# Conditioned modulation, feed-forward layers and top-2 low-rank expert routing with residual

A Trainium2 kernel in Tile, and a series of changes to it. Each change is traced through the code, then its result is given.

The kernel walks `NB` = 4 blocks of 1024 tokens, each held as four 128-row feature chunks in two halves of 512 tokens. For each block the chunks are scaled and shifted by a condition vector and per-batch sums, then a ReLU layer, an output layer, six gated low-rank experts and a residual follow. TensorE runs the large products in a Strassen-like form over sums of blocks, accumulating into the six single-bank slots of `ps_p`; VectorE and GpSimd make the sums, and VectorE and ScalarE empty the banks. The next block's modulation is a list of steps in `behind`, which `fill` pops from the front between the current block's products. Semaphores generated from the recorded accesses order the engines, and each pool tag reuses its slots once the earlier tile's accesses are done.

## The inputs

The reference program's inputs, by name, type and shape:

~~~text
x: float32 [64, 64, 512]
cond_1024: float32 [64, 256]
L0_cond_W3: float32 [256, 512]
L0_cond_b3: float32 [512]
L0_cond_W2: float32 [512, 512]
L0_cond_b2: float32 [512]
L0_ffn_W_base: float32 [512, 512]
L0_ffn_b_base: float32 [512]
L0_ffn_A_s: float32 [512, 16]
L0_ffn_B_s: float32 [16, 512]
L0_ffn_A_r: float32 [6, 512, 16]
L0_ffn_B_r: float32 [6, 16, 512]
L0_ffn_W_router: float32 [512, 6]
L0_ffn_b_router: float32 [6]
~~~

## The kernel

This version passes the check below. Parts that the changes do not touch are left out, as marked.

~~~python
from contextlib import ExitStack
from types import SimpleNamespace
import concourse.bass as bass
import concourse.tile as tile
from concourse import mybir
from concourse.bass import ts
from concourse.masks import make_identity
from concourse._compat import with_exitstack
F32 = mybir.dt.float32
AF = mybir.ActivationFunctionType
ALU = mybir.AluOpType
AX = mybir.AxisListType
PSUM = bass.MemoryType.PSUM
P = 128
B, N, D, Q = 64, 64, 512, 256
E, R, TOP_K = 6, 16, 2
T = B * N
TB = 512
NB = T // (2 * TB)
BB = 2 * TB // N
NH = N // 2
NS = TB // P
NC = D // P
KH = NC // 2
DH = D // 2
NQ = Q // P
CHUNKS = (0, 2, 1, 3)
R2 = TB // 2
G = E + 1
GR = G * R
HC = GR + E
GB = GR + 1
@with_exitstack
def adaln_ffn(ctx: ExitStack, tc: tile.TileContext, xa, x0, x1, head, w3, w2, wb, a, bcat, bb, br, outT):
    nc = tc.nc
    const = ctx.enter_context(tc.tile_pool(name="const", bufs=1))
    xpool = ctx.enter_context(tc.tile_pool(name="x", bufs=3))
    mid = ctx.enter_context(tc.tile_pool(name="mid", bufs=1))
    tmp = ctx.enter_context(tc.tile_pool(name="tmp", bufs=1))
    small = ctx.enter_context(tc.tile_pool(name="small", bufs=1))
    ps_p = ctx.enter_context(tc.tile_pool(name="ps_p", bufs=6, space=PSUM))
    ps_h = ctx.enter_context(tc.tile_pool(name="ps_h", bufs=1, space=PSUM))
    xs, vs, ss = {}, {}, {}
    pair_tags = ("u", "u22", "u21", "u12")
    def temps(name):
        return {n: tmp.tile([P, KH, TB], F32, tag=n, name=f"{n}_{name}") for n in pair_tags}
    def load_x(k):
        xs[k] = xpool.tile([P, NC, 2, TB], F32, tag="x", name=f"x_{k}")
        for c in CHUNKS:
            nc.sync.dma_start(xs[k][:, c].rearrange("p h t -> p (h t)"), x1[k, c])
    def first_rows(c):
        return xs[0][:, c].rearrange("p (g h n) -> p g h n", g=2 if c else 4, h=2)
    def loaded(src, shape, name):
        t = const.tile(shape, F32, tag=name, name=name)
        nc.sync.dma_start(t, src)
        return t
    def load_weight(src, name):
        t = const.tile([P, NC, D], F32, tag=name, name=name)
        for c in range(NC):
            nc.sync.dma_start(t[:, c, :], src[ts(c, P), :])
        return t
    NH0 = NQ * B + 2 * NC
    head_sb = const.tile([P, NH0 + NQ * P], F32, tag="head_sb", name="head_sb")
    cond_sb = head_sb[:, : NQ * B].rearrange("p (c b) -> p c b", c=NQ)
    b3_sb, b2_sb = (head_sb[:, NQ * B + n * NC : NQ * B + (n + 1) * NC] for n in range(2))
    w3_sb = const.tile([P, NC - 1, NQ, P], F32, tag="w3_sb", name="w3_sb")
    w3_of = [head_sb[:, NH0:].rearrange("p (c f) -> p c f", c=NQ)] + [w3_sb[:, f] for f in range(NC - 1)]
    w2_sb = const.tile([P, NC, D], F32, tag="w2_sb", name="w2_sb")
    xs[0] = xpool.tile([P, NC, 2 * TB], F32, tag="x", name="x_0")
    ones = nc.const_aps.tensor(1.0, (P, TB), mybir.dt.bfloat16)
    scratch = const.tile([P, 1], F32, tag="scratch", name="scratch")
    def load_x0(c, g):
        nc.sync.dma_start(xs[0][:, c, ts(g, TB)], x0[2 * c + g - 1])
    def load_xa(n):
        nc.sync.dma_start(xs[0][:, 0, ts(n, TB // 2)], xa[n])
    def load_w2(c):
        nc.sync.dma_start(w2_sb[:, c, :], w2[ts(c, P), :])
# ... lines 78 to 91 left out
    bcat_sb = const.tile([GB, D], F32, tag="bcat_sb", name="bcat_sb")
# ... lines 93 to 95 left out
    ident = const.tile([P, P], F32, tag="ident", name="ident")
    make_identity(nc, ident)
    tri = const.tile([P, E, E], F32, tag="tri", name="tri")
# ... lines 99 to 101 left out
    def weight_sums(w, name):
        b11, b12 = w[:, :KH, :DH], w[:, :KH, DH:]
        b21, b22 = w[:, KH:, :DH], w[:, KH:, DH:]
        all_t = const.tile([P, 4, KH, DH], F32, tag=name, name=name)
        t = [all_t[:, i] for i in range(4)]
        steps = [
            lambda: nc.vector.tensor_tensor(t[0], b12, b11, ALU.subtract),
            lambda: nc.vector.tensor_tensor(t[1], b22, t[0], ALU.subtract),
            lambda: nc.vector.tensor_tensor(t[2], b22, b12, ALU.subtract),
            lambda: nc.vector.tensor_tensor(t[3], b21, t[1], ALU.subtract),
        ]
        return {1: b11, 2: b21, 3: b22, 4: t[3], 5: t[0], 6: t[1], 7: t[2], "sums": all_t}, steps
    def inner_weight_side(it, b, engine=nc.vector):
        return [
            lambda: engine.tensor_tensor(it[:, 0], b(0, 1), b(0, 0), ALU.subtract),
            lambda: engine.tensor_tensor(it[:, 1], b(1, 1), it[:, 0], ALU.subtract),
            lambda: engine.tensor_tensor(it[:, 2], b(1, 1), b(0, 1), ALU.subtract),
            lambda: engine.tensor_tensor(it[:, 3], b(1, 0), it[:, 1], ALU.subtract),
        ]
    def inner_weights(w, t, groups):
        low = w.rearrange("p (o k) m -> p o k m", k=KH)
        place, steps = {}, []
        for it, outer, engine in groups:
            if outer == (1, 2):
                b = lambda c, m: low[:, :, c, ts(m, P)]
            elif outer == (3,):
                b = lambda c, m: t[3][:, c, ts(m, P)].unsqueeze(1)
            else:
                step = 3 // (len(outer) - 1)
                b = lambda c, m, step=step: t["sums"][:, ::step, c, ts(m, P)]
            place.update((o, (it, n)) for n, o in enumerate(outer))
            steps.append(inner_weight_side(it, b, engine))
        def side(o, n):
            b = {1: t[o][:, 0, :P], 2: t[o][:, 1, :P], 3: t[o][:, 1, P:]}
            it, i = place[o]
            return b[n] if n in b else it[:, {5: 0, 6: 1, 7: 2, 4: 3}[n], i]
        return side, steps
    def product(ps, i, j, w, s, start=True):
        for c in range(KH):
            nc.tensor.matmul(
                ps, w[i][:, c, ts(j, P)], s[i][:, c, :], start=start and c == 0, stop=c == KH - 1,
                skip_group_check=True,
            )
    q_sb = const.tile([P, NC, B], F32, tag="q_sb", name="q_sb")
    def idle(n):
        p = ps_p.tile([P, TB], F32, tag="pp", name="idle")
        for _ in range(n):
            nc.tensor.matmul(p, ones[:, :P], ones, start=True, stop=True)
    def embed(fs, name):
        pq = ps_h.tile([P, len(fs), B], F32, tag="ph", name=name)
        for n, f in enumerate(fs):
            for c in range(NQ):
                nc.tensor.matmul(
                    pq[:, n], w3_of[f][:, c], cond_sb[:, c, :], start=(c == 0), stop=(c == NQ - 1)
                )
        for n, f in enumerate(fs):
            nc.scalar.activation(q_sb[:, f, :], pq[:, n], AF.Relu, bias=b3_sb[:, f : f + 1])
    def modulate(k):
        vs[k] = v = xs[k]
        vsum = small.tile([P, NC, BB], F32, tag="vsum", name=f"vsum_{k}")
        nq = small.tile([P, NC, BB], F32, tag="nq", name=f"nq_{k}")
        def sums(c, half):
            bs = ts(half, BB // 2)
            xc = v[:, c].rearrange("p h (b n) -> p b h n", n=NH)[:, bs]
            q = q_sb[:, c, ts(k, BB)]
            if half == 0 and c == CHUNKS[0]:
                nc.vector.tensor_scalar(nq, q_sb[:, :, ts(k, BB)], float(N), None, ALU.mult)
            nc.vector.tensor_reduce(vsum[:, c, bs], xc, AX.XY, ALU.add)
            nc.vector.tensor_tensor(vsum[:, c, bs], vsum[:, c, bs], q[:, bs], ALU.mult)
        def batch(c, b):
            x = v[:, c, :, ts(b, NH)]
            nc.scalar.activation(x, x, AF.Identity, bias=vsum[:, c, b : b + 1], scale=nq[:, c, b : b + 1])
        return ({c: [lambda c=c, n=n: sums(c, n) for n in range(2)] for c in CHUNKS},
                {c: [lambda c=c, b=b: batch(c, b) for b in range(BB)] for c in CHUNKS})
    def batches_of(c, lo, hi):
        x = first_rows(c)
        n = BB // x.shape[1]
        x = x[:, lo // n, :, lo % n * NH : (lo % n + hi - lo) * NH]
        return x.rearrange("p h (b n) -> p h b n", n=NH)
    def batch_sums(vsum, c, lo, hi):
        n = min(hi - lo, BB // first_rows(c).shape[1])
        for b in range(lo, hi, n):
            xc = batches_of(c, b, b + n).rearrange("p h b n -> p b h n")
            nc.vector.tensor_reduce(vsum[:, c, b : b + n], xc, AX.XY, ALU.add)
    def modulate_group(v, vsum, c, lo, hi):
        nb = hi - lo
        batch_sums(vsum, c, lo, hi)
        xc = batches_of(c, lo, hi)
        vc = v[:, c, :, lo * NH : hi * NH].rearrange("p h (b n) -> p h b n", n=NH)
        sc = vsum[:, c, lo:hi]
        for h in range(2):
            nc.vector.scalar_tensor_tensor(
                vc[:, h], xc[:, h], float(N), sc.unsqueeze(2).to_broadcast([P, nb, NH]), ALU.mult, ALU.add
            )
        q = q_sb[:, c, lo:hi].unsqueeze(1).unsqueeze(3).to_broadcast([P, 2, nb, NH])
        nc.vector.tensor_tensor(vc, vc, q, ALU.mult)
    def modulate_scalar(v, vsum, nq, c, lo, hi):
        batch_sums(vsum, c, lo, hi)
        nc.vector.tensor_scalar(nq[:, c, lo:hi], q_sb[:, c, lo:hi], float(N), None, ALU.mult)
        nc.vector.tensor_tensor(vsum[:, c, lo:hi], vsum[:, c, lo:hi], q_sb[:, c, lo:hi], ALU.mult)
        for b in range(lo, hi):
            nc.scalar.activation(
                v[:, c, :, ts(b, NH)], batches_of(c, b, b + 1)[:, :, 0], AF.Identity,
                bias=vsum[:, c, b : b + 1], scale=nq[:, c, b : b + 1],
            )
    def row_sums(a, name, cols=slice(0, TB)):
        all_s = mid.tile([P, 4, KH, TB], F32, tag=name, name=name)
        s = [all_s[:, i, :, cols] for i in range(4)]
        a11, a12, a21, a22 = a[:, :KH, 0, cols], a[:, KH:, 0, cols], a[:, :KH, 1, cols], a[:, KH:, 1, cols]
        def steps(c=slice(0, KH), fourth=nc.vector):
            return [
                lambda: nc.vector.tensor_tensor(s[0][:, c], a21[:, c], a22[:, c], ALU.add),
                lambda: nc.vector.tensor_tensor(s[1][:, c], s[0][:, c], a11[:, c], ALU.subtract),
                lambda: nc.vector.tensor_tensor(s[2][:, c], a11[:, c], a21[:, c], ALU.subtract),
                lambda: fourth.tensor_tensor(s[3][:, c], a12[:, c], s[1][:, c], ALU.subtract),
            ]
        return {1: a11, 2: a12, 3: s[3], 4: a22, 5: s[0], 6: s[1], 7: s[2], "sums": all_s}, steps
    behind = []
    def fill(n):
        for _ in range(min(n, len(behind))):
            for step in behind.pop(0):
                step()
    def prepare(k, also=()):
        if k == NB:
            return
        sums, batches = modulate(k)
        made = []
        def row_step(c, n):
            if not made:
                ss[k], row_steps = row_sums(vs[k], "s")
                made.extend(row_steps(slice(c, c + 1)) for c in range(KH))
            made[c][n]()
        early, late = ([lambda c=c, n=n: row_step(c, n) for n in range(4)] for c in range(KH))
        c0, c1, c2, c3 = CHUNKS
        pairs = [batches[c][b : b + 2] for c in CHUNKS for b in range(0, BB, 2)]
        for places, steps in (((4, 4 if k == 1 else 5), sums[c1]), ((16, 16), sums[c2]), ((19, 20), sums[c3]),
                              ((25, 27, 29, 31), early)):
            for n, step in zip(places, steps):
                pairs[n].insert(0, step)
        for n, step in enumerate(also):
            pairs[n if n < 4 else 12 + n].append(step)
        behind.extend([step] for step in sums[c0])
        behind.extend(pairs)
        behind.extend([step] for step in late + prepare_inner(k))
    def inner_row_steps(to, a, engine=nc.vector):
        return [
            lambda: engine.tensor_tensor(to(0), a(0, 1), a(1, 1), ALU.add),
            lambda: engine.tensor_tensor(to(1), to(0), a(0, 0), ALU.subtract),
            lambda: engine.tensor_tensor(to(2), a(0, 0), a(0, 1), ALU.subtract),
            lambda: engine.tensor_tensor(to(3), a(1, 0), to(1), ALU.subtract),
        ]
    def prepare_inner(k):
        s = {}
        def places():
            s["sums"] = mid.tile([P, 4, 4, R2], F32, tag="inner_s", name=f"inner_s_{k}")
            s["first"] = mid.tile([P, 4, 1, R2], F32, tag="inner_s1", name=f"inner_s1_{k}")
        def late_places():
            s["two"] = mid.tile([P, 4, 1, R2], F32, tag="inner_s1", name=f"inner_two_{k}")
            late = mid.tile([P, 4, KH, TB], F32, tag="sy", name=f"inner_late_{k}").rearrange("p n k t -> p (n k t)")
            s["four"] = late[:, : 4 * R2].rearrange("p (n o t) -> p n o t", n=4, o=1)
            s["e3"] = late[:, 4 * R2 : 8 * R2].rearrange("p (j t) -> p j t", j=KH)
        steps = lambda g, a, engine=nc.vector: inner_row_steps(lambda n: s[g][:, n], a, engine)
        of = lambda h: lambda c, r: vs[k][:, KH + c, h, ts(r, R2)].unsqueeze(1)
        where = {1: ("first", 0), 2: ("two", 0), 4: ("four", 0), 5: ("sums", 0), 6: ("sums", 1), 7: ("sums", 2),
                 3: ("sums", 3)}
        def side(o, n):
            a = ss[k][o]
            direct = {1: a[:, 0, :R2], 2: a[:, 1, :R2], 4: a[:, 1, R2:]}
            if n in direct:
                return direct[n]
            g, i = where[o]
            return s[g][:, {5: 0, 6: 1, 7: 2, 3: 3}[n], i]
        inner[k] = dict(s=side, e3=lambda: s["e3"], places=late_places,
                        late=steps("two", of(0), nc.gpsimd) + steps("four", of(1), nc.gpsimd))
        first = steps("first", lambda c, r: vs[k][:, c, 0, ts(r, R2)].unsqueeze(1))
        first.insert(0, places)
        return first + steps("sums", lambda c, r: ss[k]["sums"][:, :, c, ts(r, R2)])
    def relu(y, f, h, src, cols=slice(0, TB)):
        nc.scalar.activation(y[:, f, h, cols], src, AF.Relu, bias=b2_sb[:, f : f + 1])
    def first_mixed(y):
        vs[0] = v = xpool.tile([P, NC, 2, TB], F32, tag="x", name="v_0")
        vsum = small.tile([P, NC, BB], F32, tag="vsum", name="vsum_0")
        nq = small.tile([P, NC, BB], F32, tag="nq", name="nq_0")
        half, cols = BB // 2, BB // 2 * NH
        other = slice(cols, TB)
        s, s_steps = row_sums(v, "s", other)
        def part(p, c, f, lo, hi):
            nc.tensor.matmul(
                p[:, :, lo * NH : hi * NH], w2_sb[:, c, ts(f, P)], v[:, c, :, lo * NH : hi * NH],
                start=(c == 0 and lo == 0), stop=(c == NC - 1), skip_group_check=True,
            )
        def without_sums(c):
            for j in range(KH):
                nc.tensor.matmul(
                    px[:, j], w2_sb[:, c, ts(j, P)], v[:, c, 0, other],
                    start=(c == 0 and j == 0), stop=(c % KH == KH - 1),
                    skip_group_check=True,
                )
# ... lines 300 to 302 left out
        p0 = [ps_p.tile([P, 2, cols], F32, tag="pp", name=f"py_{f}") for f in range(NC)]
        px = ps_p.tile([P, KH, cols], F32, tag="pp", name="yx_0")
        p1 = mid.tile([P, 4, 1, R2], F32, tag="inner_s1", name="p1_0").rearrange("p n o t -> p (n o t)")
        p1 = p1[:, : KH * cols].rearrange("p (j t) -> p j t", j=KH)
        for c in range(NC):
            pieces = ((0, half // 2), (half // 2, half)) if c == 0 else ((0, half),)
            for lo, hi in pieces:
                modulate_group(v, vsum, c, lo, hi)
                for f in range(NC):
                    part(p0[f], c, f, lo, hi)
                if c == 0 and lo == 0:
                    embed(range(1, NC), "pq")
            if c > 0:
                modulate_scalar(v, vsum, nq, c - 1, half, BB)
            if c == KH:
                for n in range(KH):
                    without_sums(n)
        nc.scalar.copy(p1, px)
        modulate_scalar(v, vsum, nq, NC - 1, half, BB)
        for f in range(NC):
            nc.scalar.activation(y[:, f, :, :cols], p0[f], AF.Relu, bias=b2_sb[:, f : f + 1])
        for c in range(KH, NC):
            without_sums(c)
        load_x(2)
        for step in t2_steps + inner_steps[:4] + s_steps():
            step()
        prepare(1, tb_steps + inner_steps[4:])
        fill(1)
# ... lines 331 to 333 left out
        banks = [ps_p.tile([P, KH, cols], F32, tag="pp", name=f"y{n}_0") for n in "ywz"]
        for j in range(KH):
# ... lines 336 to 339 left out
            product(py, 6, j, t2, s, start=j == 0)
            nc.vector.tensor_tensor(u, py, p1[:, j], ALU.add)
            product(pw, 5, j, t2, s, start=j == 0)
            nc.vector.tensor_tensor(r, pw, u, ALU.add)
# ... lines 344 to 355 left out
    def first_inner(k, y):
        order = (1, 5, 6, 7, 2, 3, 4)
        prepare(k + 1)
        t_side, s_side = inner_t, inner[k]["s"]
        inner[k]["places"]()
        pairs, e3 = temps(k), inner[k]["e3"]()
        p1, p5, u, v7 = (pairs[n] for n in ("u", "u22", "u21", "u12"))
        plus = {1: None, 5: None, 6: p1, 7: u, 2: p1, 3: e3, 4: v7}
        out = {1: p1, 5: p5, 6: u, 7: v7, 2: p1, 3: e3, 4: v7}
        lo, hi = slice(0, TB // 2), slice(TB // 2, TB)
        bank = {}
        add = lambda o, a, b: nc.vector.tensor_tensor(o, a, b, ALU.add)
        def open_banks(t):
            for n in "ab":
                bank[n, t] = ps_p.tile([P, TB], F32, tag="pp", name=f"i{n}_{k}_{t}")
        def q(n, t):
            o = order[t]
            b, cols = {1: ("a", lo), 2: ("a", lo), 5: ("a", hi), 3: ("a", hi), 6: ("b", lo), 7: ("b", hi), 4: ("b", hi)}[n]
            nc.tensor.matmul(
                bank[b, t][:, cols], t_side(o, n), s_side(o, n), start=n == 1, stop=True,
                skip_group_check=True,
            )
        def seed_y(t):
            nc.scalar.copy(bank["b", t][:, lo], bank["a", t][:, lo])
        def seed_z(t):
            nc.scalar.copy(bank["b", t][:, hi], bank["b", t][:, lo])
        def take_w5(t):
            o = order[t]
            r, w5 = out[o][:, 1, hi], bank["a", t][:, hi]
            if plus[o] is None:
                nc.scalar.copy(r, w5)
            else:
                add(r, w5, plus[o][:, 1, hi])
        def take_u(t):
            o = order[t]
            c, y = out[o][:, 1, lo], bank["b", t][:, lo]
            if plus[o] is None:
                nc.scalar.copy(c, y)
            else:
                add(c, y, plus[o][:, 1, lo])
        def take_22(t):
            r = out[order[t]][:, 1, hi]
            add(r, bank["b", t][:, hi], r)
        def take_1(t):
            o = order[t]
            a, c, e = bank["a", t], out[o], plus[o]
            if e is c:
                add(c[:, :, lo], a.rearrange("p (j t) -> p j t", j=KH), c[:, :, lo])
                return
            if e is None:
                nc.scalar.copy(c[:, 0, lo], a[:, lo])
            else:
                add(c[:, 0, lo], a[:, lo], e[:, 0, lo])
            add(c[:, 1, lo], a[:, hi], c[:, 1, lo])
        def take_21(t):
            o = order[t]
            c, z, e = out[o][:, 0, hi], bank["b", t][:, hi], plus[o]
            if e is None:
                nc.scalar.copy(c, z)
            else:
                add(c, z, e[:, 0, hi])
        def relus(c, f, h, cols=slice(0, TB), js=range(KH)):
            for j in js:
                relu(y, f + j, h, c[:, j, cols], cols)
# ... lines 420 to 427 left out
        q(6, 0)
        take_u(0)
        seed_z(0)
        q(3, 0)
        q(6, 1)
        take_u(1)
        seed_z(1)
        q(7, 0)
        take_22(0)
        q(2, 1)
        for step in inner[k]["late"]:
            step()
        fill(2)
        for t in range(2, 7):
# ... lines 442 to 450 left out
            if t > 2:
                take_u(t - 1)
            take_w5(t)
            fill(1)
# ... lines 455 to 465 left out
            if order[t - 2] == 2:
                relus(p1, 0, 0)
            fill(2 if t in (4, 5) else 1)
        take_1(5)
        relus(e3, KH, 0, lo)
# ... lines 471 to 474 left out
        take_22(6)
        take_u(6)
        relus(p5, KH, 1)
        q(3, 6)
# ... lines 479 to 481 left out
        def rest():
            q(4, 6)
            take_21(6)
            relus(v7, 0, 1, hi)
        return rest
    w = const.tile([P, 2 * NS, G], F32, tag="w", name="w")
    nc.gpsimd.memset(w[:, :, 0:1], 1.0)
    hw = const.tile([P, 2 * NS, GB], F32, tag="hw", name="hw")
    nc.gpsimd.memset(hw[:, :, GR:], 1.0)
    def weigh(k, ph):
        nc.vector.tensor_tensor(
            hw[:, :, :GR].rearrange("p s (g r) -> p s g r", r=R),
            ph[:, :, :GR].rearrange("p s (g r) -> p s g r", r=R),
            w.unsqueeze(3).to_broadcast([P, 2 * NS, G, R]),
            ALU.mult,
        )
    def turn(k):
        pt = ps_h.tile([P, 2 * NS, P], F32, tag="ph", name=f"pt_{k}")
        hwT = small.tile([P, 2, TB], F32, tag="hwT", name=f"hwT_{k}")
        for s in range(2 * NS):
            nc.tensor.transpose(pt[:GB, s, :], hw[:, s, :], ident)
        for h in range(2):
            nc.scalar.copy(hwT[:GB, h], pt[:GB, ts(h, NS)].rearrange("p s t -> p (s t)"))
        return hwT
    def difference(k, hwT):
        hwd = small.tile([P, TB], F32, tag="hwd", name=f"hwd_{k}")
        nc.gpsimd.tensor_tensor(hwd[:GB], hwT[:GB, 0], hwT[:GB, 1], ALU.subtract)
        return hwd
    def gate(k, ph, between=()):
        between = list(between)
        def others():
            if between:
                between.pop(0)()
        shape = [P, 2 * NS, E]
        lg = small.tile(shape, F32, tag="lg", name=f"lg_{k}")
        nc.vector.tensor_tensor(
            lg, ph[:, :, GR:HC], br_sb.unsqueeze(1).to_broadcast(shape), ALU.add
        )
        mx = small.tile([P, 2 * NS], F32, tag="mx", name=f"mx_{k}")
        nc.vector.tensor_reduce(mx, lg, AX.X, ALU.max)
        nc.vector.tensor_tensor(lg, lg, mx.unsqueeze(2).to_broadcast(shape), ALU.subtract)
        g = small.tile(shape, F32, tag="g", name=f"g_{k}")
        nc.scalar.activation(g, lg, AF.Exp)
        others()
        sm = small.tile([P, 2 * NS], F32, tag="sm", name=f"sm_{k}")
        nc.vector.tensor_reduce(sm, g, AX.X, ALU.add)
        rs = small.tile([P, 2 * NS], F32, tag="rs", name=f"rs_{k}")
        nc.vector.reciprocal(rs, sm)
        nc.vector.tensor_tensor(g, g, rs.unsqueeze(2).to_broadcast(shape), ALU.mult)
        pair = [P, 2 * NS, E, E]
        gj = g.unsqueeze(2).to_broadcast(pair)
        ge = g.unsqueeze(3).to_broadcast(pair)
        gt = small.tile(pair, F32, tag="gt", name=f"gt_{k}")
        eq = small.tile(pair, F32, tag="eq", name=f"eq_{k}")
        nc.vector.tensor_tensor(eq, gj, ge, ALU.is_equal)
        others()
        nc.vector.tensor_tensor(gt, gj, ge, ALU.is_gt)
        nc.vector.tensor_tensor(eq, eq, tri.unsqueeze(1).to_broadcast(pair), ALU.mult)
        nc.vector.tensor_tensor(gt, gt, eq, ALU.add)
        others()
        rank = small.tile(shape, F32, tag="rank", name=f"rank_{k}")
        nc.vector.tensor_reduce(rank, gt, AX.X, ALU.add)
        nc.vector.scalar_tensor_tensor(w[:, :, 1:G], rank, float(TOP_K), g, ALU.is_lt, ALU.mult)
    def load_rows(k):
        res = {}
        for n, (f, h) in zip(pair_tags[2:3] + pair_tags[:2] + pair_tags[3:], ((1, 0), (1, 1), (0, 0), (0, 1))):
            res[f, h] = tmp.tile([P, KH, TB], F32, tag=n, name=f"x{n}_{k}")
            nc.sync.dma_start(
                res[f, h], x1[k, f * KH : (f + 1) * KH, :, ts(h, TB)].rearrange("c p t -> p c t")
            )
        return res
    def two_products(k, y, res):
        parts = mid.tile([P, 4, KH, TB], F32, tag="s", name=f"parts_{k}")
        plain = mid.tile([P, 4, 4, R2], F32, tag="inner_s", name=f"inner_y_{k}")
        p1, p2 = parts[:, 0], parts[:, 1]
        operand = {1: y[:, :KH, 0], 2: y[:, KH:, 0]}
        s_side, sums_of = row_places(plain, lambda o: operand[o], {o: (o - 1, (0, 1, 2, 3)) for o in (1, 2)})
        tools = inner_tools(k, "h", (1, 2), low_side, s_side, {1: None, 2: None}, {1: p1, 2: p2})
        for o in (1, 2):
            for step in sums_of(o, lambda c, r, o=o: operand[o][:, c, ts(r, R2)], nc.gpsimd):
                step()
        def first_part():
            tools.open_banks(0)
            tools.q(1, 0)
            tools.q(5, 0)
            tools.seed_y(0)
            tools.take_w5(0)
        def second_part():
            tools.q(6, 0)
            tools.seed_z(0)
            tools.take_u(0)
        def third_part(ph):
            tools.open_banks(1)
            tools.q(1, 1)
            tools.q(5, 1)
            tools.seed_y(1)
            def first():
                tools.q(7, 0)
                tools.q(3, 0)
                tools.q(6, 1)
                tools.seed_z(1)
                tools.q(2, 0)
                tools.take_11(0)
                tools.take_w5(1)
                tools.take_u(1)
                tools.take_22(0)
            gate(k, ph, (first, lambda: tools.take_12(0)))
            tools.q(4, 0)
            tools.take_21(0)
            tools.q(7, 1)
            tools.take_22(1)
            tools.q(3, 1)
            tools.q(2, 1)
        def fourth_part():
            tools.q(4, 1)
            tools.take_21(1)
            tools.add(res[0, 0], res[0, 0], p2, nc.gpsimd)
        return {6: first_part, 7: second_part, "gate": third_part, "end": fourth_part, "p1": p1,
                "one": lambda: tools.take_1(1)}
    def second(k, y, ph, res, two=None):
        sy = sys_[k]
        ps = {}
        def bank(name, j):
            ps[name, j] = ps_p.tile([P, TB], F32, tag="pp", name=f"o{name}_{k}_{j}")
            return ps[name, j]
        def prod(i, j, name, start=True):
            product(bank(name, j) if start else ps[name, j], i, j, tb, sy, start=start)
        def seed(name, source, j):
            nc.scalar.copy(bank(name, j), ps[source, j])
        def row(f, h):
            return res[f // KH, h][:, f % KH]
        def with_x(name, j, f, h):
            t = row(f, h)
            nc.vector.tensor_tensor(t, ps[name, j], t, ALU.add)
            return t
        def routed(name, j, f, hw):
            nc.tensor.matmul(
                ps[name, j], bcat_sb[:, ts(f, P)], hw, start=False, stop=True, skip_group_check=True
            )
        def finish(name, j, f, h):
            nc.sync.dma_start(outT[k, f, h], with_x(name, j, f, h))
        def leave(p, f, h, add):
            nc.vector.tensor_tensor(add, p, add, ALU.add)
            nc.sync.dma_start(outT[k, f, h], add)
        places = list(range(9, 0, -1))
        most = {9: 4, 8: 5, 7: 6}
        def share():
            n = places.pop(0)
            left = len(behind) - 13
            fill(min(left, most.get(n, 6)) if left > 0 else -(-len(behind) // n))
        u12, u22 = {}, {}
        if two:
            copy_in = lambda name, j, source: nc.scalar.copy(bank(name, j), source)
            two["gate"](ph)
            weigh(k, ph)
            two["one"]()
            for j in range(KH):
                copy_in("y", j, two["p1"][:, j])
                prod(6, j, "y", start=False)
            two["end"]()
            for j in range(KH):
                seed("z", "y", j)
                u12[j] = with_x("y", j, KH + j, 0)
                share()
            prod(7, 0, "z", start=False)
            u22[0] = with_x("z", 0, KH, 1)
            hwT = turn(k)
            prod(7, 1, "z", start=False)
            u22[1] = with_x("z", 1, KH + 1, 1)
            for j in range(KH):
                copy_in("x", j, two["p1"][:, j])
        else:
            gate(k, ph)
            prod(1, 0, "x")
            seed("y", "x", 0)
            prod(1, 1, "x")
            seed("y", "x", 1)
            prod(6, 0, "y", start=False)
            seed("z", "y", 0)
            prod(2, 0, "x", start=False)
            weigh(k, ph)
            u12[0] = with_x("y", 0, KH, 0)
            share()
            prod(7, 0, "z", start=False)
            u22[0] = with_x("z", 0, KH, 1)
            prod(6, 1, "y", start=False)
            seed("z", "y", 1)
            u12[1] = with_x("y", 1, KH + 1, 0)
            share()
            prod(2, 1, "x", start=False)
            prod(7, 1, "z", start=False)
            u22[1] = with_x("z", 1, KH + 1, 1)
            hwT = turn(k)
        hwd = difference(k, hwT)
        for step in beside[k]:
            step()
        share()
        prod(4, 0, "z", start=False)
        prod(5, 0, "w")
        share()
        routed("x", 0, 0, hwT[:GB, 0])
        finish("x", 0, 0, 0)
# ... lines 684 to 686 left out
        leave(ps["w", 0], KH, 1, u22[0])
        share()
        prod(5, 1, "w")
        routed("w", 1, KH + 1, hwT[:GB, 1])
        leave(ps["w", 1], KH + 1, 1, u22[1])
        share()
        routed("x", 1, 1, hwT[:GB, 0])
        finish("x", 1, 1, 0)
        share()
        prod(4, 1, "z", start=False)
        routed("z", 1, 1, hwT[:GB, 1])
        finish("z", 1, 1, 1)
        share()
        prod(3, 0, "w", start=False)
        routed("w", 0, KH, hwd[:GB])
        leave(ps["w", 0], KH, 0, u12[0])
        share()
        prod(3, 1, "w", start=False)
        routed("w", 1, KH + 1, hwd[:GB])
        leave(ps["w", 1], KH + 1, 0, u12[1])
    def inner_tools(k, name, order, t_side, s_side, plus, out, passed_on=lambda t, j, cols: None):
# ... lines 708 to 710 left out
        def open_banks(t):
            for n in "ab":
                bank[n, t] = ps_p.tile([P, TB], F32, tag="pp", name=f"{name}{n}_{k}_{t}")
        def accumulate(p, w, s, start=False):
            nc.tensor.matmul(p, w, s, start=start, stop=True, skip_group_check=True)
        def q(n, t):
            o = order[t]
            b, cols = {1: ("a", lo), 2: ("a", lo), 5: ("a", hi), 3: ("a", hi), 6: ("b", lo), 7: ("b", hi), 4: ("b", hi)}[n]
            accumulate(bank[b, t][:, cols], t_side(o, n), s_side(o, n), n == 1)
        def seed_y(t):
            nc.scalar.copy(bank["b", t][:, lo], bank["a", t][:, lo])
        def seed_z(t):
            nc.scalar.copy(bank["b", t][:, hi], bank["b", t][:, lo])
        def take(t, src, at, j, cols):
            c, e = out[order[t]][:, j, cols], plus[order[t]]
            if e is None:
                nc.scalar.copy(c, src[:, at])
            else:
                add(c, src[:, at], e[:, j, cols])
        take_w5 = lambda t: take(t, bank["a", t], hi, 1, hi)
        take_u = lambda t: take(t, bank["b", t], lo, 1, lo)
        def take_22(t):
            r = out[order[t]][:, 1, hi]
            add(r, bank["b", t][:, hi], r)
            passed_on(t, 1, hi)
        def take_11(t):
            take(t, bank["a", t], lo, 0, lo)
        def take_12(t):
            c = out[order[t]][:, 1, lo]
            add(c, bank["a", t][:, hi], c)
        def take_1(t):
            c = out[order[t]]
            if plus[order[t]] is c:
                add(c[:, :, lo], bank["a", t].rearrange("p (j t) -> p j t", j=KH), c[:, :, lo])
            else:
                take_11(t)
                take_12(t)
            passed_on(t, slice(0, KH), lo)
        def take_21(t):
            take(t, bank["b", t], hi, 0, hi)
            passed_on(t, 0, hi)
        return SimpleNamespace(**locals())
    def row_places(tile, operand, place):
        def side(o, n):
            a = operand(o)
            direct = {1: a[:, 0, :R2], 2: a[:, 1, :R2], 4: a[:, 1, R2:]}
            if n in direct:
                return direct[n]
            i, at = place[o]
            return tile[:, at[{5: 0, 6: 1, 7: 2, 3: 3}[n]], i]
        def steps(o, a, engine=nc.vector):
            i, at = place[o]
            return inner_row_steps(lambda n: tile[:, at[n], i], a, engine)
        return side, steps
    def second_inner(k, y, res):
        order = (1, 2, 5, 4, 3)
        lo, hi = slice(0, R2), slice(R2, TB)
        plain = xpool.tile([P, NC, 2, TB], F32, tag="x", name="inner_y").rearrange("p c h t -> p (c h t)")
        plain = plain.rearrange("p (n o t) -> p n o t", n=4, o=4)
        parts = mid.tile([P, 4, KH, TB], F32, tag="s", name=f"parts_{k}")
        p1, p5 = (parts[:, n] for n in range(2))
        x11, x12, x21, x22 = res[0, 0], res[1, 0], res[0, 1], res[1, 1]
        sy, hws = {}, {}
# ... lines 774 to 777 left out
        plus = {1: None, 2: x11, 5: None, 4: x21, 3: x12}
        out = {1: p1, 2: x11, 5: p5, 4: x21, 3: x12}
        def passed_on(t, j, cols):
            o = order[t]
            if o == 5:
                add(x12[:, j, cols], x12[:, j, cols], p5[:, j, cols])
                add(x22[:, j, cols], x22[:, j, cols], p5[:, j, cols], nc.gpsimd)
            if o in (5, 4, 3):
                f, h, t = {5: (KH, 1, x22), 4: (0, 1, x21), 3: (KH, 0, x12)}[o]
                j = slice(j, j + 1) if isinstance(j, int) else j
                queue = nc.scalar if o == 3 and cols == hi else nc.sync
                queue.dma_start(
                    outT[k, f + j.start : f + j.stop, h, :, cols].rearrange("f p t -> p f t"), t[:, j, cols]
                )
        tools = inner_tools(k, "j", order, wide["t"], s_side, plus, out, passed_on)
        add, bank, accumulate, open_banks = tools.add, tools.bank, tools.accumulate, tools.open_banks
        q, seed_y, seed_z = tools.q, tools.seed_y, tools.seed_z
        take_w5, take_u, take_22, take_1, take_21 = (
            tools.take_w5, tools.take_u, tools.take_22, tools.take_1, tools.take_21
        )
        def run(steps):
            for step in steps:
                step()
        of_y = lambda f, h: lambda c, r: y[:, f + c, h, ts(r, R2)]
        run(sums_of(1, of_y(0, 0), nc.gpsimd))
        def row_side():
            run(sums_of(2, of_y(KH, 0)))
            got, steps = row_sums(y, "sy")
            sy.update(got)
            steps = steps(fourth=nc.gpsimd)
            run(steps[:3])
            fourth.extend(steps[3:])
        def late_sums():
            of_s = lambda o: lambda c, r: sy[o][:, c, ts(r, R2)]
            run(sums_of(5, of_s(5), nc.gpsimd))
            run(sums_of(4, of_y(KH, 1), nc.gpsimd))
            run(fourth)
            run(sums_of(3, of_s(3), nc.gpsimd))
        fourth = []
        routed_of = {5: ("second", KH), 4: ("second", 0), 3: ("less", KH)}
        def routed(t, n):
# ... lines 819 to 826 left out
            elif n == 22:
                accumulate(bank["b", t][:, hi], w[1], hw[:, hi])
            else:
                accumulate(bank["b", t][:, hi], bcat_d[:, f // KH], hw[:, hi])
        def first_part():
            open_banks(0)
            q(1, 0)
            q(5, 0)
            seed_y(0)
            take_w5(0)
        def second_part():
            q(6, 0)
            seed_z(0)
            take_u(0)
        def leave(f, h, t):
            for j in range(KH):
                nc.sync.dma_start(outT[k, f + j, h], t[:, j])
        def seed(j, name, source):
            bank[name, j] = ps_p.tile([P, TB], F32, tag="pp", name=f"o{name}_{k}_{j}")
            nc.scalar.copy(bank[name, j], source)
        def main_part(ph):
# ... lines 848 to 851 left out
            def first():
                q(7, 0)
                q(3, 0)
                q(6, 1)
                seed_z(1)
                q(2, 0)
                tools.take_11(0)
                take_w5(1)
                take_22(0)
# ... lines 861 to 864 left out
            take_22(1)
            take_u(1)
            q(3, 1)
            q(2, 1)
# ... lines 869 to 871 left out
            for j in range(KH):
                seed(j, "y", p1[:, j])
                product(bank["y", j], 6, j, tb, sy, start=False)
            q(4, 1)
            take_21(1)
            for j in range(KH):
                seed(j, "z", bank["y", j])
                add(x12[:, j], bank["y", j], x12[:, j])
            product(bank["z", 0], 7, 0, tb, sy, start=False)
# ... lines 881 to 883 left out
            for j in range(KH):
                for x in (x21, x22):
                    add(x[:, j], bank["z", j], x[:, j])
            add(x11, x11, p1, nc.gpsimd)
            hws["less"] = difference(k, hwT)[:GB]
            for t in (2, 3):
# ... lines 890 to 894 left out
            pr = ps_h.tile([P, 2 * NS, P], F32, tag="ph", name=f"pr_{k}")
# ... lines 896 to 948 left out
    all_t = const.tile([P, 4, 7, P], F32, tag="inner_t", name="inner_t")
# ... lines 950 to 953 left out
    low_t = const.tile([P, 4, 2, P], F32, tag="low_t", name="low_t")
    low_side, low_steps = inner_weights(wb_sb, tb, [(low_t, (1, 2), nc.gpsimd)])
    wide = {}
    bcat_d = const.tile([GB, KH, P], F32, tag="bcat_d", name="bcat_d")
# ... lines 958 to 962 left out
    def wide_sums():
        place = xpool.tile([P, NC, 2, TB], F32, tag="x", name="inner_tb").rearrange("p c h t -> p (c h t)")
        place = place[:, : 12 * P].rearrange("p (n o m) -> p n o m", n=4, o=3)
        high, (beside[1], beside[2]) = inner_weights(
            wb_sb, tb, [(place[:, :, :2], (5, 4), nc.gpsimd), (place[:, :, 2:], (3,), nc.gpsimd)]
        )
        wide["t"] = lambda o, n: (low_side if o in (1, 2) else high)(o, n)
    for k in range(NB):
        y = mid.tile([P, NC, 2, TB], F32, tag="y", name=f"y_{k}")
# ... lines 972 to 981 left out
        ph = ps_h.tile([P, 2 * NS, P], F32, tag="ph", name=f"ph_{k}")
# ... lines 983 to 1009 left out
def kernel(**inputs):
# ... lines 1011 to 1042 left out
    for name, v in host.items():
        v = np.ascontiguousarray(v)
        arrays[f"in_{name}_dram"] = v
        args.append(
            nc.dram_tensor(f"in_{name}_dram", v.shape, mybir.dt.from_np(v.dtype), kind="ExternalInput").ap()
        )
    args.append(nc.dram_tensor("out_dram", (NB, NC, 2, P, TB), F32, kind="ExternalOutput").ap())
# ... lines 1050 to 1055 left out
~~~

## The check

Each version is built for the chip and then run in the instruction-level simulator with its race detector on. The run must end, and the outputs must be finite and agree with the reference within bounds. A version can fail by a data race (a PSUM bank conflict among them), a semaphore race, a deadlock, NaN or inf, wrong values, a read of memory that it has not written, or a refusal by the build. The simulator fills memory that was never written with NaN and refuses most reads of bytes that still belong to an earlier tile. Tile gives a tile its slot at its first write; tiles of one tag take their slots in the order in which the code first writes them, while other ready work may be reordered; a deadlock over slots is found when the kernel is built.

## Change 1, to the kernel above

~~~diff
--- before.py
+++ after.py
@@ -236,7 +236,7 @@
         pairs = [batches[c][b : b + 2] for c in CHUNKS for b in range(0, BB, 2)]
         for places, steps in (((4, 4 if k == 1 else 5), sums[c1]), ((16, 16), sums[c2]), ((19, 20), sums[c3]),
                               ((25, 27, 29, 31), early)):
-            for n, step in zip(places, steps):
+            for n, step in reversed(list(zip(places, steps))):
                 pairs[n].insert(0, step)
         for n, step in enumerate(also):
             pairs[n if n < 4 else 12 + n].append(step)
~~~

The change makes `prepare` insert each group's steps into `pairs` in reverse, so steps sharing a place run in listed order. Two things are to be checked: whether both halves of `sums` for a chunk write their `vsum` columns before any `batch` that reads them, and whether the `early` row steps still run in order after the `batch` calls whose chunks they read.

`pairs` holds 32 lists of two `batch` calls, eight lists per chunk in the order 0, 2, 1, 3, and `fill` pops `behind` from the front. Chunk 0's two sums are entries ahead of all of them, and the first also writes `nq`. Chunk 2's sums go to places 4 and 4, or 4 and 5, ahead of its batches at 8 to 15. Chunk 1's go to 16 twice: half 1 is inserted at index 0, then half 0 in front of it, and both stand before batches 0 and 1. Chunk 3's go to 19 and 20, ahead of 24. Each half reads and writes only its eight columns `vsum[:, c, bs]`. Every bias column is therefore written before its batch.

The four `early` steps have the distinct places 25, 27, 29 and 31, so the insertion loop's direction leaves their order unchanged. `s[1]` reads `s[0]` and `s[3]` reads `s[1]`, which ascending places satisfy. For `slice(0, 1)` they read chunks 0 and 2, whose last batches are in `pairs[15]`. Both places hold.

Verdict: it passes the check.

Result: the version passed the check.

## Change 2, to the kernel above

This one passes the check and is taken as given; a later change starts from it.

~~~diff
--- before.py
+++ after.py
@@ -216,7 +216,7 @@
                 lambda: fourth.tensor_tensor(s[3][:, c], a12[:, c], s[1][:, c], ALU.subtract),
             ]
         return {1: a11, 2: a12, 3: s[3], 4: a22, 5: s[0], 6: s[1], 7: s[2], "sums": all_s}, steps
-    behind = []
+    behind, held = [], []
     def fill(n):
         for _ in range(min(n, len(behind))):
             for step in behind.pop(0):
~~~

## Change 3, on top of change 1

This one passes the check and is taken as given; a later change starts from it.

~~~diff
--- before.py
+++ after.py
@@ -167,7 +167,8 @@
             if half == 0 and c == CHUNKS[0]:
                 nc.vector.tensor_scalar(nq, q_sb[:, :, ts(k, BB)], float(N), None, ALU.mult)
             nc.vector.tensor_reduce(vsum[:, c, bs], xc, AX.XY, ALU.add)
-            nc.vector.tensor_tensor(vsum[:, c, bs], vsum[:, c, bs], q[:, bs], ALU.mult)
+            if half:
+                nc.vector.tensor_tensor(vsum[:, c], vsum[:, c], q, ALU.mult)
         def batch(c, b):
             x = v[:, c, :, ts(b, NH)]
             nc.scalar.activation(x, x, AF.Identity, bias=vsum[:, c, b : b + 1], scale=nq[:, c, b : b + 1])
@@ -216,7 +217,7 @@
                 lambda: fourth.tensor_tensor(s[3][:, c], a12[:, c], s[1][:, c], ALU.subtract),
             ]
         return {1: a11, 2: a12, 3: s[3], 4: a22, 5: s[0], 6: s[1], 7: s[2], "sums": all_s}, steps
-    behind = []
+    behind, held = [], []
     def fill(n):
         for _ in range(min(n, len(behind))):
             for step in behind.pop(0):
@@ -234,8 +235,12 @@
         early, late = ([lambda c=c, n=n: row_step(c, n) for n in range(4)] for c in range(KH))
         c0, c1, c2, c3 = CHUNKS
         pairs = [batches[c][b : b + 2] for c in CHUNKS for b in range(0, BB, 2)]
-        for places, steps in (((4, 4 if k == 1 else 5), sums[c1]), ((16, 16), sums[c2]), ((19, 20), sums[c3]),
-                              ((25, 27, 29, 31), early)):
+        among = [((4, 4 if k == 1 else 5), sums[c1]), ((25, 27, 29, 31), early)]
+        if k == 1:
+            among += [((16, 16), sums[c2]), ((19, 20), sums[c3])]
+        else:
+            held.extend(sums[c2] + sums[c3])
+        for places, steps in among:
             for n, step in reversed(list(zip(places, steps))):
                 pairs[n].insert(0, step)
         for n, step in enumerate(also):
@@ -583,17 +588,19 @@
                 tools.q(2, 0)
                 tools.take_11(0)
                 tools.take_w5(1)
-                tools.take_u(1)
                 tools.take_22(0)
             gate(k, ph, (first, lambda: tools.take_12(0)))
             tools.q(4, 0)
             tools.take_21(0)
             tools.q(7, 1)
             tools.take_22(1)
+            tools.take_u(1)
             tools.q(3, 1)
             tools.q(2, 1)
-        def fourth_part():
+        def fourth_part(seeds):
+            seeds[0]()
             tools.q(4, 1)
+            seeds[1]()
             tools.take_21(1)
             tools.add(res[0, 0], res[0, 0], p2, nc.gpsimd)
         return {6: first_part, 7: second_part, "gate": third_part, "end": fourth_part, "p1": p1,
@@ -638,18 +645,20 @@
             for j in range(KH):
                 copy_in("y", j, two["p1"][:, j])
                 prod(6, j, "y", start=False)
-            two["end"]()
+            while held:
+                held.pop(0)()
+            two["end"]([lambda j=j: seed("z", "y", j) for j in range(KH)])
             for j in range(KH):
-                seed("z", "y", j)
                 u12[j] = with_x("y", j, KH + j, 0)
-                share()
+            share()
             prod(7, 0, "z", start=False)
             u22[0] = with_x("z", 0, KH, 1)
             hwT = turn(k)
+            for j in range(KH):
+                copy_in("x", j, two["p1"][:, j])
             prod(7, 1, "z", start=False)
             u22[1] = with_x("z", 1, KH + 1, 1)
-            for j in range(KH):
-                copy_in("x", j, two["p1"][:, j])
+            share()
         else:
             gate(k, ph)
             prod(1, 0, "x")
~~~

## Change 4, on top of change 2

~~~diff
--- before.py
+++ after.py
@@ -234,9 +234,13 @@
         early, late = ([lambda c=c, n=n: row_step(c, n) for n in range(4)] for c in range(KH))
         c0, c1, c2, c3 = CHUNKS
         pairs = [batches[c][b : b + 2] for c in CHUNKS for b in range(0, BB, 2)]
-        for places, steps in (((4, 4 if k == 1 else 5), sums[c1]), ((16, 16), sums[c2]), ((19, 20), sums[c3]),
-                              ((25, 27, 29, 31), early)):
-            for n, step in zip(places, steps):
+        among = [((4, 4 if k == 1 else 5), sums[c1]), ((25, 27, 29, 31), early)]
+        if k == 1:
+            among += [((16, 16), sums[c2]), ((19, 20), sums[c3])]
+        else:
+            held.extend(sums[c2] + sums[c3])
+        for places, steps in among:
+            for n, step in reversed(list(zip(places, steps))):
                 pairs[n].insert(0, step)
         for n, step in enumerate(also):
             pairs[n if n < 4 else 12 + n].append(step)
~~~

The change reverses step insertion in `prepare` and, when `k` is not 1, puts the sums of `c2` and `c3` into `held` instead of `pairs`. Two things are to be checked: whether every step put into `held` runs before the `batch` calls that read its `vsum` columns, and whether steps sharing one place in `pairs` may run in the new order.

For `k` other than 1, `held.extend(sums[c2] + sums[c3])` stores four steps, two halves each of chunks 1 and 3. The name `held` first appears in the version this one starts from, whose single changed line binds an empty list; this diff adds only the `extend`. Older lines cannot pop a list that they never had, so the four steps never run.

`first_inner` calls `prepare(k + 1)`, so block 1 makes the entries for block 2. Those write chunks 0 and 2 of `vsum_2`. `pairs[16]` then begins with `batch(1, 0)`, whose bias `vsum[:, c, b : b + 1]` is column 0 of chunk 1, which nothing wrote. The tag `vsum` has one slot (`bufs=1`), and those bytes still belong to `vsum_1`. The read is refused; a chip would add the previous block's sums.

The reversed insertion is harmless. At the shared places 4 and 16 of block 1, half 0 now precedes half 1, and each reduces and multiplies only its own `bs` columns. Block 1 gets all its sums, so the break comes with block 2.

Verdict: it reads memory that it has not written, or goes out of bounds.

Result: the version read memory that it had not written, or went out of bounds.

~~~text
RuntimeError: Attempt to read data for sbuf tensor vsum_2_610 (id: 59) accessed memory that's potentially conflicting with
  - vsum_1_290 (line 161, id: 33)
~~~

## Change 5, on top of change 3

~~~diff
--- before.py
+++ after.py
@@ -217,7 +217,7 @@
                 lambda: fourth.tensor_tensor(s[3][:, c], a12[:, c], s[1][:, c], ALU.subtract),
             ]
         return {1: a11, 2: a12, 3: s[3], 4: a22, 5: s[0], 6: s[1], 7: s[2], "sums": all_s}, steps
-    behind, held = [], []
+    behind = []
     def fill(n):
         for _ in range(min(n, len(behind))):
             for step in behind.pop(0):
@@ -235,12 +235,8 @@
         early, late = ([lambda c=c, n=n: row_step(c, n) for n in range(4)] for c in range(KH))
         c0, c1, c2, c3 = CHUNKS
         pairs = [batches[c][b : b + 2] for c in CHUNKS for b in range(0, BB, 2)]
-        among = [((4, 4 if k == 1 else 5), sums[c1]), ((25, 27, 29, 31), early)]
-        if k == 1:
-            among += [((16, 16), sums[c2]), ((19, 20), sums[c3])]
-        else:
-            held.extend(sums[c2] + sums[c3])
-        for places, steps in among:
+        for places, steps in (((4, 4 if k == 1 else 5), sums[c1]), ((16, 16), sums[c2]), ((19, 20), sums[c3]),
+                              ((25, 27, 29, 31), early)):
             for n, step in reversed(list(zip(places, steps))):
                 pairs[n].insert(0, step)
         for n, step in enumerate(also):
@@ -645,8 +641,6 @@
             for j in range(KH):
                 copy_in("y", j, two["p1"][:, j])
                 prod(6, j, "y", start=False)
-            while held:
-                held.pop(0)()
             two["end"]([lambda j=j: seed("z", "y", j) for j in range(KH)])
             for j in range(KH):
                 u12[j] = with_x("y", j, KH + j, 0)
~~~

The change removes `held` and its drain in `second`, and puts the sums of `c2` and `c3` back into `pairs` for every `k`. Two things are to be checked: whether the half 0 step precedes the half 1 step and both precede their chunk's `batch` calls, and whether the moved seeds and `share()` calls in `second` are right without the drain before them.

Half 1's multiply covers all 16 columns of `vsum[:, c]`, so it needs half 0 first. Chunk 0's sums are two entries of `behind` in that order, ahead of `pairs[0]`. Chunk 2's sit at 4 and 4, or 4 and 5, and its batches start at 8. At 16 twice, `reversed` inserts half 1 and then half 0 in front of it, and chunk 1's batches follow in the same list. Chunk 3's sit at 19 and 20, before 24. `fill` pops in that order whichever call runs it, so no drain is needed.

Each `z` seed reads `ps["y", j]` after `prod(6, j, "y", start=False)`; `with_x("y", ...)` only reads that bank. When `z` 1 is first written the live banks are `bank["b", 1]` of `two_products`, two `y` and two `z`: five of six slots, since `take_1(1)` was the last reader of `bank["a", 1]`. The queued steps use only SBUF pools. Two `share()` calls precede `difference(k, hwT)`, as in the `else` branch, so `places` is popped equally. All uses of `held` are gone.

Verdict: it passes the check.

Result: the version passed the check.
